# A change to a kernel

A Trainium2 kernel in raw Bass. Each change is traced through the code before it is run; then its result is given, and at the end why.

## The inputs

From the reference program:

~~~python
kernel_name = 'mk_seq_postln_d1_jaxref_r4_cb6094'
_drawn_inputs = setup_inputs
def setup_inputs(seed: int=0):
    np.random.seed(seed)
    _w = jnp.asarray
    def _L0_attn_setup():
        import jax, jax.numpy as jnp
        import numpy as np
        B, T, D = (4, 1024, 256)
        def _rmsnorm(y, w):
            return y * jax.lax.rsqrt(jnp.mean(y * y, axis=-1, keepdims=True) + 1e-06) * w
        key = jax.random.key(seed)
        ks = jax.random.split(key, 6)
        std = np.sqrt(2.0 / D).astype(np.float32)
        return {'x': jax.random.normal(ks[0], (B, T, D), dtype=jnp.float32), 'Wr': jax.random.normal(ks[1], (D, D), dtype=jnp.float32) * std, 'Wk': jax.random.normal(ks[2], (D, D), dtype=jnp.float32) * std, 'Wv': jax.random.normal(ks[3], (D, D), dtype=jnp.float32) * std, 'Wo': jax.random.normal(ks[4], (D, D), dtype=jnp.float32) * std, 'decay': jnp.ones((D,), dtype=jnp.float32) * 0.99, 'ln_w': jnp.ones((D,), dtype=jnp.float32)}
    _L0_attn_in = _L0_attn_setup()
    def _L0_ffn_setup():
        import jax, jax.numpy as jnp
        import numpy as np
        def _binarize(w):
            alpha = jax.lax.stop_gradient(jnp.mean(jnp.abs(w), axis=1, keepdims=True))
            bw = alpha * jnp.sign(w)
            return w + jax.lax.stop_gradient(bw - w)
        key = jax.random.key(seed)
        k1, k2, k3, k4, k5 = jax.random.split(key, 5)
        D, H = (256, 1024)
        x = jax.random.normal(k1, (64, 196, D), dtype=jnp.float32)
        w1 = jax.random.normal(k2, (H, D), dtype=jnp.float32) * 0.02
        b1 = jax.random.normal(k3, (H,), dtype=jnp.float32) * 0.02
        w2 = jax.random.normal(k4, (D, H), dtype=jnp.float32) * 0.02
        b2 = jax.random.normal(k5, (D,), dtype=jnp.float32) * 0.02
        return {'x': x, 'w1': w1, 'b1': b1, 'w2': w2, 'b2': b2}
    _L0_ffn_in = _L0_ffn_setup()
    _d = {'L0_attn_x': _L0_attn_in['x'], 'L0_attn_Wr': _L0_attn_in['Wr'], 'L0_attn_Wk': _L0_attn_in['Wk'], 'L0_attn_Wv': _L0_attn_in['Wv'], 'L0_attn_Wo': _L0_attn_in['Wo'], 'L0_attn_decay': _L0_attn_in['decay'], 'L0_attn_ln_w': _L0_attn_in['ln_w'], 'L0_ffn_w1': _L0_ffn_in['w1'], 'L0_ffn_b1': _L0_ffn_in['b1'], 'L0_ffn_w2': _L0_ffn_in['w2'], 'L0_ffn_b2': _L0_ffn_in['b2']}
    _x0 = _d['L0_attn_x']
    _d['L0_attn_x'] = jax.random.normal(jax.random.fold_in(jax.random.key(seed), 1), (8, 2048, 256), dtype=_x0.dtype)
    del _x0
    return _d
def setup_inputs(seed=0):
    import zlib
    import numpy as np
    out = dict(_drawn_inputs(seed))
    spreads = {'L0_attn_decay': (0.9900000095367432, 0.2), 'L0_attn_ln_w': (1.0, 0.2)}
    factors = {'L0_ffn_b1': 8.0, 'L0_ffn_b2': 2.923}
    for name, (base, spread) in spreads.items():
        noise = np.random.default_rng([zlib.crc32(name.encode()), seed]).standard_normal(out[name].shape)
        drawn = base * np.exp(spread * noise) if base else spread * noise
        out[name] = jnp.asarray(drawn.astype(out[name].dtype))
    for name, factor in factors.items():
        out[name] = (out[name] * factor).astype(out[name].dtype)
    return out
~~~

## The kernel

This version passes the check below. Parts that the changes do not touch are left out, as marked.

~~~python
import concourse.bass as bass
from concourse import mybir
from contextlib import ExitStack
P = 128
def postln_layer_kernel(nc, x, Wr, Wk, Wv, Wo, decay, ln_w, w1, b1, w2, b2, out):
    fp32, fp16, bf16 = mybir.dt.float32, mybir.dt.float16, mybir.dt.bfloat16
    ALU, ACT, AX = mybir.AluOpType, mybir.ActivationFunctionType, mybir.AxisListType
    B, T, D = x.shape
    H = w1.shape[0]
    CH = 512
    CPB = T // CH
    NCH = B * CPB
    TT = CH // P
    DC = D // P
    HC = H // P
# ... lines 16 to 21 left out
    EPS_RMS, EPS_LN = 1e-6, 1e-5
    CLIP_SCALE, LOG_CLIP = 1e-10, 23.025850929940457
    CLIP_DEC = 1e-7
# ... lines 25 to 27 left out
    with ctx:
        def sb(name, shape, dt=fp32):
            return ctx.enter_context(nc.sbuf_tensor(name, shape, dt))
        def sem(name):
            return ctx.enter_context(nc.semaphore(name))
        ident = sb("ident", [P, P])
        ones_col = sb("ones_col", [P, 1])
# ... lines 35 to 37 left out
        proj_hi = sb("proj_hi", [P, 3, DC, D], fp16)
        proj_lo = sb("proj_lo", [P, 3, DC, D], fp16)
        wo_hi = sb("wo_hi", [P, DC, D], fp16)
        wo_lo = sb("wo_lo", [P, DC, D], fp16)
# ... lines 42 to 45 left out
        b2_row = sb("b2_row", [P, TT, D])
        alpha2_row = sb("alpha2_row", [P, TT // 2, D])
        diag = sb("diag", [P, DC, P])
        fold = sb("fold", [P, TT, P // TT])
# ... lines 50 to 52 left out
        x_sq = sb("x_sq", [P, TT, D], bf16)
        hid_scale = sb("hid_scale", [P, 1])
        decay_f = sb("decay_f", [P, DC, CH])
        clip_g = sb("clip_g", [P, DC, T])
        w_inv = sb("w_inv", [P, 3])
        proj_in = sb("proj_in", [P, 3, DC, D])
        wo_in = sb("wo_in", [P, DC, D])
        w1_in = sb("w1_in", [P, HC, D])
        w2_in = sb("w2_in", [P, DC, H])
        w1_sgn = sb("w1_sgn", [P, HC, D], fp16)
        w2_sgn = sb("w2_sgn", [P, DC, H], fp16)
        steps = sb("steps", [P, T])
        rows = sb("rows", [2 * DC + HC, P])
        rows_c = sb("rows_c", [P, 2 * DC + HC])
        lnw_c = rows_c[:, DC:2 * DC]
        b1c = rows_c[:, 2 * DC:2 * DC + HC]
        dec_c = sb("dec_c", [P, 2, DC])
# ... lines 70 to 76 left out
        x_in = [sb(f"x_in{n}", [P, TT, D]) for n in range(CPB)]
        x_scl = sb("x_scl", [P, CPB, 5])
        x_root = sb("x_root", [P, 1])
        x_st = sb("x_st", [P, 2, TT, D], fp16)
        x_t = sb("x_t", [P, 2, TT, DC, P], fp16)
        x_hi, x_lo = x_t[:, 0], x_t[:, 1]
        r_tanh = sb("r_tanh", [P, DC, CH])
        k_sb = sb("k_sb", [P, DC, CH])
        kvg = sb("kvg", [P, DC, CH])
        state = [sb(f"state{n}", [P, DC, CH]) for n in range(2)]
        y = sb("y", [P, DC, CH])
        y_hi = sb("y_hi", [P, DC, CH], fp16)
        y_lo = sb("y_lo", [P, DC, CH], fp16)
# ... lines 90 to 94 left out
        y_sq = sb("y_sq", [P, DC, CH])
        y_sqs = sb("y_sqs", [P, CH])
        ms = sb("ms", [P, TT])
        root = sb("root", [P, TT])
        rms = sb("rms", [P, TT])
        u = sb("u", [P, TT, D])
# ... lines 101 to 106 left out
        res = [sb(f"res{n}", [P, TT, D]) for n in range(CPB)]
        x1_st = sb("x1_st", [P, 2, TT, D], fp16)
        x1_t = sb("x1_t", [P, 2, TT, DC, P], fp16)
        x1_hi, x1_lo = x1_t[:, 0], x1_t[:, 1]
        hid = sb("hid", [P, HC, CH])
        hid_hi = sb("hid_hi", [P, HC, CH], fp16)
        hid_lo = sb("hid_lo", [P, HC, CH], fp16)
# ... lines 114 to 123 left out
        z_t = w1_in[:, 0:TT, :]
        y_second = x1_st[:, :, :, :].rearrange("p s tt d -> p (s tt d)").bitcast(fp32).rearrange(
            "p (c t) -> p c t", c=DC)
        ps_o = ctx.enter_context(nc.psum_tensor("ps_o", [P, 2, CH], fp32))
        ps_f = ctx.enter_context(nc.psum_tensor("ps_f", [P, 2, CH], fp32))
        ps_r = ctx.enter_context(nc.psum_tensor("ps_r", [P, 3, CH], fp32))
        ps_s = ctx.enter_context(nc.psum_tensor("ps_s", [P, CH], fp32))
        f1_bank = [ps_f[:, 0, :], ps_f[:, 1, :], ps_r[:, 2, :]]
        NF = len(f1_bank)
        proj_bank = [ps_o[:, 0, :], ps_o[:, 1, :], ps_f[:, 0, :]]
        o_tok = ps_o[:, :, :].rearrange("p a (b d) -> p (a b) d", d=D)
        z_bank = [t[:, n, 0:D] for t in (ps_o, ps_r) for n in range(2)]
        o_last = ps_r[:, 0:2, :].rearrange("p a (b d) -> p (a b) d", d=D)
        x_bank, x_split = [ps_r[:, 1:3, :], ps_o, ps_f], [(x_hi, x_lo), (x1_hi, x1_lo), (x_hi, x_lo)]
        ps_sums = ps_s[:, 0:TT * TT]
# ... lines 139 to 141 left out
        ps_rows = ps_s[:, P // 2:P // 2 + 2 * DC + HC]
        ps_womax = ps_f[:, 0, 0:2]
        ps_arow = ps_s[:, CH - D:CH]
        w_max_16 = w_max[:, :].bitcast(bf16)[:, 1::2]
        s_proj_in = [sem(f"proj_in_s{n}") for n in range(3)]
        s_wo_in, s_w1_in, s_w2_in = (sem(n) for n in ("wo_in_s", "w1_in_s", "w2_in_s"))
        s_rows_in, s_rows_t, s_rows, s_b2_in = (sem(n) for n in ("rows_in_s", "rows_t_s", "rows_s", "b2_in_s"))
        s_zeroed, s_ident, s_const = sem("zeroed_s"), sem("ident_s"), sem("const_s")
        s_wmax, s_wsum = sem("wmax_s"), sem("wsum_s")
        s_setup_pe, s_setup_ev, s_setup_v, s_setup_a = (sem(n) for n in ("setup_pe", "setup_ev", "setup_v", "setup_a"))
# ... lines 152 to 158 stand in the diff
        s_xscl, s_xun = sem("xscl_s"), sem("xun_s")
        s_xtmp = sem("xtmp_s")
        s_tx, s_xh, s_xl, s_xt = sem("tx_s"), sem("xh_s"), sem("xl_s"), sem("xt_s")
        s_proj, s_r, s_kg, s_kvg = sem("proj_s"), sem("r_s"), sem("kg_s"), sem("kvg_s")
        s_scan, s_y, s_ysq, s_ysqs = sem("scan_s"), sem("y_s"), sem("ysq_s"), sem("ysqs_s")
        s_yq, s_yq2, s_yscl, s_yinv2, s_yh, s_yl = (sem(n) for n in (
            "yq_s", "yq2_s", "yscl_s", "yinv2_s", "yh_s", "yl_s"))
        s_bounds, s_xbounds = sem("bounds_s"), sem("xbounds_s")
        s_sums, s_root = sem("sums_s"), sem("root_s")
        s_fold, s_ypart, s_msall = sem("fold_s"), sem("ypart_s"), sem("msall_s")
        s_o, s_ms, s_rms, s_u = sem("o_s"), sem("ms_s"), sem("rms_s"), sem("u_s")
        s_ust, s_umv, s_uve, s_urstd = sem("ust_s"), sem("umv_s"), sem("uve_s"), sem("urstd_s")
        s_x1, s_t1, s_x1h, s_x1l, s_x1t = sem("x1_s"), sem("t1_s"), sem("x1h_s"), sem("x1l_s"), sem("x1t_s")
        s_hh_odd = sem("hh_odd_s")
        s_issued = sem("issued_s")
        s_f1, s_gelu, s_hh, s_hl = sem("f1_s"), sem("gelu_s"), sem("hh_s"), sem("hl_s")
        s_f2, s_zmul, s_x1b, s_zadd = sem("f2_s"), sem("zmul_s"), sem("x1b_s"), sem("zadd_s")
        s_diag, s_arow = sem("diag_s"), sem("arow_s")
        s_hidden, s_hread, s_row = sem("hidden_s"), sem("hidden_read_s"), sem("alpha2_row_s")
        s_xsq, s_xroot = sem("xsq_s"), sem("xroot_s")
        s_zst, s_zmv, s_zve, s_zrstd, s_zout = sem("zst_s"), sem("zmv_s"), sem("zve_s"), sem("zrstd_s"), sem("zout_s")
        s_zlast = sem("zlast_s")
        s_uneg, s_ushift = sem("uneg_s"), sem("ushift_s")
        s_zneg, s_zshift = sem("zneg_s"), sem("zshift_s")
        s_stored = [sem(f"stored_s{n}") for n in range(CPB)]
# ... lines 184 to 194 left out
        def banks(t):
            return t.rearrange("p a (b d) -> p (a b) d", d=D)
        def tile_groups(left):
            n = HC // 2 if left > 2 else 1
            return [slice(h, h + n) for h in range(0, HC, n)]
        POOL_TILES = [[2, 3], [1, 3, 5, 6]]
        ACT_TILES = [[h for h in range(HC) if h not in tiles] for tiles in POOL_TILES]
        pairs = [slice(h, h + 2) for h in range(0, HC, 2)]
        block = ctx.enter_context(nc.Block())
        @block.sync
# ... lines 205 to 210 stand in the diff
            load(1, 0, 1)
            sp.dma_start(wo_in[:, :, :], Wo.rearrange("(c p) d -> p c d", p=P)).then_inc(s_wo_in, 16)
            sp.dma_start(w1_in[:, :, :], w1.rearrange("(c p) d -> p c d", p=P)).then_inc(s_w1_in, 16)
            sp.dma_start(w2_in[:, :, :], w2.rearrange("(c p) h -> p c h", p=P)).then_inc(s_w2_in, 16)
            load(2, 0, 2)
            for n in range(CPB):
                sp.sem_inc(s_stored[n], 16)
            sp.sem_inc(s_zout, TT)
            sp.sem_inc(s_xt, 16)
            sp.sem_inc(s_x1t, 16)
            sp.sem_inc(s_zadd, 1)
            sp.dma_start(b2_row[:, :, :], b2.rearrange("(o n d) -> o n d", o=1, n=1).to_broadcast(
                [P, TT, D])).then_inc(s_b2_in, 16)
            load(3, 0, 3)
            sp.wait_ge(s_sgn, 1)
            sp.dma_start(w1T[:, :, :, :].rearrange("p hc dc t -> p (hc dc) t"),
                         w1_sgn[:, :, :].rearrange("p hc d -> p (hc d)"), transpose=True).then_inc(s_w1T, 16)
            sp.wait_ge(s_sgn2, 1)
            sp.dma_start(w2T[:, :, :, :].rearrange("p dc hc t -> p (dc hc) t"),
                         w2_sgn[:, :, :].rearrange("p dc h -> p (dc h)"), transpose=True).then_inc(s_w2T, 16)
            def transpose(dst, src):
                return sp.dma_start(dst[:, :, :, :, :].rearrange("p s tt dc t -> p (s tt dc) t"),
                                    src[:, :, :, :].rearrange("p s tt d -> p (s tt d)"), transpose=True)
            def step(i, b, j, left):
                if left > 4:
                    sp.wait_ge(s_u, TT * i + TT)
                    load(i + 4, b + 1, j)
                if left > 2:
                    sp.wait_ge(s_x1l, i + 2)
                    sp.wait_ge(s_f1, HC * i + HC)
                    sp.sem_inc(s_issued, 1)
                    transpose(x1_t, x1_st).then_inc(s_x1t, 16)
                if left > 3:
                    sp.wait_ge(s_xl, i + 4)
                    sp.wait_ge(s_proj, 6 * i + 18)
                    sp.sem_inc(s_issued, 1)
                    transpose(x_t, x_st).then_inc(s_xt, 16)
                if left == 1:
                    for part in (slice(0, 2), slice(2, 3), slice(3, TT)):
                        if part.stop <= TT // 2:
                            sp.wait_ge(s_zout, TT * i + TT + part.stop)
                        else:
                            sp.wait_ge(s_zlast, part.stop - TT // 2)
                        sp.dma_start(out_v[i][:, part], res[j][:, part, :]).then_inc(s_stored[j], 16)
            steps_of(sp, lambda: None, step)
            for n in range(CPB):
                sp.wait_ge(s_stored[n], 16 + 16 * B + (32 if n == CPB - 1 else 0))
        @block.tensor
        def _(pe):
            def transposes(dst, src, c, tts=range(TT)):
                for tt in tts:
                    for dc in range(DC):
                        last = nc.tensor.transpose(banks(dst)[:, tt, dc * P:(dc + 1) * P],
                                                   src[:, tt, dc * P:(dc + 1) * P], ident[:, :])
                return last
# ... lines 266 to 271 left out
            def R(c, first, looped=True, ecs=range(DC), slot=0, ms=range(3)):
# ... lines 273 to 277 left out
                for ec in ecs:
                    for m in ms:
# ... lines 280 to 292 left out
                        for w, xx in ((proj_hi, x_split[slot][0]), (proj_hi, x_split[slot][1]),
                                      (proj_lo, x_split[slot][0])):
                            if first and not ec and not m and n == DC:
                                pe.wait_ge(s_xl, c + 1)
                            if first and not ec and n == 2 * DC:
                                pe.wait_ge(s_setup_ev, m + 1)
                            for dc in range(DC):
                                last = nc.tensor.matmul(ps_r[:, m, :], w[:, m, dc, ec * P:(ec + 1) * P],
                                                        xx[:, :, dc, :], start=(n == 0), stop=(n == 3 * DC - 1))
# ... lines 302 to 316 stand in the diff
                elif k == 1:
                    pe.wait_ge(s_u, TT)
                def high(tt):
                    for dc in range(DC):
                        for n, w in enumerate((wo_hi, wo_lo)):
                            nc.tensor.matmul(dst[:, tt, :], y_hi[:, dc, tt * P:(tt + 1) * P], w[:, dc, :],
                                             start=(dc == 0 and n == 0), stop=False)
                def low(tt):
                    for dc in range(DC):
                        last = nc.tensor.matmul(dst[:, tt, :], y_lo[:, dc, tt * P:(tt + 1) * P], wo_hi[:, dc, :],
                                                start=False, stop=(dc == DC - 1))
                    return last
# ... lines 329 to 337 left out
            def T1(c, j, first):
                if not first:
                    pe.wait_ge(s_gelu, HC * c)
                for tt in range(TT):
                    pe.wait_ge(s_x1, TT * c + tt + 1)
                    last = transposes(ps_f[:, :, :], res[j], c, (tt,))
                last.then_inc(s_t1, 1)
            def F1(c, left, tiles=range(HC), moved=False, gates=2, sums_of=None):
# ... lines 346 to 349 left out
                for hc in tiles:
# ... lines 351 to 356 left out
                    if sums_of is not None:
                        pe.wait_ge(s_yq, sums_of + 1)
                        if left > 3:
                            pe.wait_ge(s_xtmp, sums_of + 3)
                    for dc in range(DC):
                        for n, xx in enumerate((x1_hi, x1_lo)):
                            last = nc.tensor.matmul(f1_bank[hc % NF], w1T[:, hc, dc, :],
                                                    xx[:, :, dc, :], start=(dc == 0 and n == 0),
                                                    stop=(dc == DC - 1 and n == 1))
                            if dc == DC - 1 and n == 1:
                                last.then_inc(s_f1, 1)
                            if sums_of is not None and dc == DC - 1 and n == 0:
                                sum_rows(sums_of)
# ... lines 370 to 376 left out
            def sum_bounds(c, left):
                pe.wait_ge(s_ysq, 2 * c + 2)
# ... lines 379 to 382 left out
                if left > 3:
                    pe.wait_ge(s_xtmp, c + 2)
# ... lines 385 to 390 left out
            def F2(c, left, pieces):
# ... lines 392 to 396 left out
                for tiles, hcs in pieces:
                    for hc in hcs:
                        if tiles[0] == 0:
                            pe.wait_ge(s_hl, HC * c + hc + 1)
                        for tt in tiles:
                            for n, hh in enumerate((hid_hi, hid_lo)):
                                last = nc.tensor.matmul(o_tok[:, tt, :], hh[:, hc, tt * P:(tt + 1) * P],
                                                        w2T[:, :, hc, :], start=(hc == 0 and n == 0),
                                                        stop=(hc == HC - 1 and n == 1))
                    if tiles[-1] % 2:
                        last.then_inc(s_f2, 1)
            def F2_last(c):
                pe.wait_ge(s_zmul, 2 * c)
                def products(tt, hcs):
                    for hc in hcs:
                        pe.wait_ge(s_hl, HC * c + hc + 1)
                        for n, hh in enumerate((hid_hi, hid_lo)):
                            last = nc.tensor.matmul(z_bank[tt], hh[:, hc, tt * P:(tt + 1) * P], w2T[:, :, hc, :],
                                                    start=(hc == 0 and n == 0), stop=(hc == HC - 1 and n == 1))
                        if hc == HC - 1:
                            last.then_inc(s_f2, 1)
# ... lines 418 to 428 left out
            def alpha2_to_row():
                pe.wait_ge(s_diag, 1)
                for dc in range(DC):
                    last = nc.tensor.matmul(ps_arow[:, dc * P:(dc + 1) * P], ones_sq[:, :], diag[:, dc, :],
                                            start=True, stop=True)
                last.then_inc(s_arow, 1)
            def proj_transposes(n):
                pe.wait_ge(s_proj_in[n], 16)
                for dc in range(DC):
                    for ec in range(DC):
                        last = nc.tensor.transpose(proj_bank[n][:, dc * D + ec * P:dc * D + (ec + 1) * P],
                                                   proj_in[:, n, ec, dc * P:(dc + 1) * P], ident[:, :])
                last.then_inc(s_setup_pe, 1)
            def wo_transposes():
                pe.wait_ge(s_wo_in, 16)
                for dc in range(DC):
                    for ec in range(DC):
                        last = nc.tensor.transpose(ps_f[:, 1, dc * D + ec * P:dc * D + (ec + 1) * P],
                                                   wo_in[:, ec, dc * P:(dc + 1) * P], ident[:, :])
                last.then_inc(s_setup_pe, 1)
            def prologue():
                n = 2 * DC + HC
                pe.wait_ge(s_ident, 1)
                pe.wait_ge(s_rows_in, 48)
                nc.tensor.transpose(ps_rows, rows[:, :], ident[0:n, 0:n]).then_inc(s_rows_t, 1)
# ... lines 454 to 458 left out
                pe.wait_ge(s_xtmp, 1)
# ... lines 460 to 465 left out
                R(0, True, looped=False, ecs=(0,), ms=(0,))
                pe.wait_ge(s_wscl, 2)
                sum_wmax(ps_wmax[:, 2:3], 2, 1, 3)
                R(0, True, looped=False, ecs=(0,), ms=(1,))
                R(0, True, looped=False, ecs=(0,), ms=(2,))
                pe.wait_ge(s_wscl, 3)
                sum_xbound(1)
                wo_transposes()
                TX(1, 0, 1, True, slot=1)
                sum_wmax(ps_womax, 3, 2, 5)
                R(0, True, looped=False, ecs=(1,))
                R(1, False, looped=False, ecs=(0,), slot=1)
# ... lines 478 to 483 stand in the diff
                idle_products(ps_f[:, 1, :], 6)
                R(2, False, looped=False, ecs=(1,), slot=2, ms=range(2))
                T1(0, 0, True)
                R(2, False, looped=False, ecs=(1,), slot=2, ms=(2,))
                pe.wait_ge(s_ms, 1)
                sum_wmax(ps_wmax[:, 5:6], 5, 1, 6)
                sum_bounds(1, NCH)
# ... lines 491 to 495 left out
                pe.wait_ge(s_ms, 2)
                idle_products(ps_s, 8)
                pe.wait_ge(s_xtmp, 4)
                alpha2_to_row()
                pe.wait_ge(s_w2T, 16)
            def step(i, b, j, left):
# ... lines 502 to 512 left out
                if left > 2:
                    pe.wait_ge(s_ms, i + 2)
# ... lines 515 to 527 left out
        def _(act):
# ... lines 529 to 533 left out
            def r_gates(c, j, ecs=range(DC)):
                act.wait_ge(s_xun, c + 1)
                for ec in ecs:
                    act.wait_ge(s_proj, 6 * c + 3 * ec + 3)
                    nc.scalar.activation(r_tanh[:, ec, :], ps_r[:, 2, :], ACT.Tanh,
                                         scale=x_scl[:, j, 4:5]).then_inc(s_r, 1)
            def ysq(c, ecs=range(DC), y=y):
                for ec in ecs:
                    act.wait_ge(s_y, 2 * c + ec + 1)
                    nc.scalar.activation(y_sq[:, ec, :], y[:, ec, :], ACT.Square,
                                         accum_out=bounds[:, ec:ec + 1]).then_inc(s_ysq, 1)
# ... lines 545 to 583 left out
                act.dma_start(out_v[c], res[j][:, :, :]).then_inc(s_stored[j], 16)
            def norm2(c, j, last=False):
                act.wait_ge(s_zshift, c + 1)
                for tt in range(TT // 2 if last else TT):
                    nc.scalar.activation(res[j][:, tt, :], res[j][:, tt, :], ACT.Identity,
                                         bias=z_shift[:, tt:tt + 1], scale=z_rstd[:, tt:tt + 1]).then_inc(s_zout, 1)
            def hh(c, part):
# ... lines 591 to 599 stand in the diff
            nc.scalar.activation(dec_c[:, 1, :], dec_c[:, 0, :], ACT.Ln).then_inc(s_setup_a, 1)
            act.wait_ge(s_const, 1)
            nc.scalar.activation(warm[:, :], ones_col[:, :], ACT.Exp)
            def proj_split_hi(n):
                act.wait_ge(s_setup_pe, n + 1)
                act.wait_ge(s_wscl, n + 1)
# ... lines 606 to 612 stand in the diff
            def wo_split_hi():
                act.wait_ge(s_setup_pe, 4)
                act.wait_ge(s_lnw, 1)
                for dc in range(DC):
                    nc.scalar.activation(wo_hi[:, dc, :], ps_f[:, 1, dc * D:(dc + 1) * D], ACT.Copy,
                                         scale=lnw_scl[:, dc:dc + 1]).then_inc(s_wo_hi, 1)
            def signs(src, dst, landed, done_s):
                act.wait_ge(landed, 16)
                nc.scalar.activation(dst[:, :, :], src[:, :, :], ACT.Sign).then_inc(done_s, 1)
            def alphas1():
                act.wait_ge(s_w1_in, 16)
                for hc in range(HC):
                    nc.scalar.activation(w1_in[:, hc, :], w1_in[:, hc, :], ACT.Abs,
# ... lines 626 to 635 left out
            def prologue():
                xh(0, 0)
                proj_split_hi(0)
                clip_table(0)
                proj_split_hi(1)
                clip_table(1)
                proj_split_hi(2)
                xsq(1, 0, 1)
                r_gates(0, 0, (0,))
# ... lines 645 to 652 stand in the diff
                r_gates(1, 1, (0,))
                yh(0)
                xh(2, 2, slot=2)
                clip_table(3)
# ... lines 657 to 663 stand in the diff
                r_gates(2, 2, (0,))
                act.wait_ge(s_sgn2, 1)
                alphas2()
                x1h(0, 1)
                ysq(1, (1,), y=y_second)
                r_gates(2, 2, (1,))
                act.wait_ge(s_ready, 1)
# ... lines 671 to 684 left out
            def second_part(i, b, j, left):
                hh(i, tile_groups(left)[1])
                r_gates(i + 2, (j + 2) % CPB, (0,))
                norm1(i + 1, b + (j + 1) // CPB, (j + 1) % CPB)
                x1h_rows(i + 1, (j + 1) % CPB)
                r_gates(i + 2, (j + 2) % CPB, (1,))
                if left > 3:
                    xh_rows(i + 3, (j + 3) % CPB)
            def step(i, b, j, left):
# ... lines 694 to 706 left out
                elif left > 1:
# ... lines 708 to 711 left out
                    for part in tile_groups(left - 1):
                        if part.start > 3 or left == 2:
                            gelu(i + 1, range(part.start, part.stop))
                        if part.start in ACT_TILES[left == 2]:
                            hh(i + 1, part)
# ... lines 717 to 725 left out
        def _(dve):
# ... lines 727 to 731 left out
            def take_xbound(c, j):
                dve.wait_ge(s_xbounds, c + 1)
                nc.vector.tensor_scalar(x_scl[:, j, 1:2], ps_bounds[:, DC:DC + 1], TINY, 1.0 / TOP ** 2, ALU.max,
                                        ALU.mult).then_inc(s_xtmp, 1)
            def take_bounds(c, xj=None):
                dve.wait_ge(s_bounds, c + 1)
                nc.vector.tensor_reduce(y_q[:, 0:1], ps_bounds[:, 0:DC], AX.X, ALU.add).then_inc(s_yq, 1)
                if xj is not None:
                    nc.vector.tensor_scalar(x_scl[:, xj, 1:2], ps_bounds[:, DC:DC + 1], TINY, 1.0 / TOP ** 2, ALU.max,
                                            ALU.mult).then_inc(s_xtmp, 1)
                dve.wait_ge(s_yq, c + 1)
                nc.vector.tensor_scalar(y_q[:, 1:2], y_q[:, 0:1], 1.0 / YTOP ** 2, TINY, ALU.mult,
                                        ALU.max).then_inc(s_yq2, 1)
            def kvs(c, j, ec, between=None):
                dve.wait_ge(s_xun, c + 1)
                dve.wait_ge(s_proj, 6 * c + 3 * ec + 1)
                nc.vector.scalar_tensor_tensor(out=k_sb[:, ec, :], in0=ps_r[:, 0, :], scalar=x_scl[:, j, 2:3],
                                               in1=clip_g[:, ec, j * CH:(j + 1) * CH], op0=ALU.mult,
# ... lines 750 to 757 left out
            def scans(c, j, ec, y=y):
                dve.wait_ge(s_kvg, DC * c + ec + 1)
                dve.wait_ge(s_r, DC * c + ec + 1)
                first = state[(j + 1) % 2][:, ec, CH - 1:CH] if j % CPB else 0.0
                nc.vector.tensor_tensor_scan(state[j % 2][:, ec, :], decay_f[:, ec, :], kvg[:, ec, :], first,
                                             ALU.mult, ALU.add).then_inc(s_scan, 1)
                dve.wait_ge(s_scan, 2 * c + ec + 1)
                nc.vector.scalar_tensor_tensor(out=y[:, ec, :], in0=r_tanh[:, ec, :], scalar=1.0,
                                               in1=state[j % 2][:, ec, :], op0=ALU.add,
                                               op1=ALU.mult).then_inc(s_y, 1)
            def yl(c, y=y):
                dve.wait_ge(s_yh, c + 1)
                nc.vector.scalar_tensor_tensor(out=y_lo[:, :, :], in0=y[:, :, :], scalar=y_scl[:, :],
# ... lines 771 to 777 stand in the diff
            def mean_sq(c):
                dve.wait_ge(s_sums, c + 1)
# ... lines 780 to 787 stand in the diff
                    dve.wait_ge(s_x1, TT * c)
                for tt in range(TT):
                    if tt % 2 == 0:
                        dve.wait_ge(s_o, 2 * c + tt // 2 + 1)
                    nc.vector.scalar_tensor_tensor(out=u[:, tt, :], in0=src[:, tt, :], scalar=rms[:, tt:tt + 1],
                                                   in1=x_in[j][:, tt, :], op0=ALU.mult,
                                                   op1=ALU.add).then_inc(s_u, 1)
# ... lines 795 to 821 left out
            def hl(c, part, tail=None, first=False):
                if first:
                    dve.wait_ge(s_hh, part.stop)
                elif tail is None:
                    dve.wait_ge(s_hh, HC * c + (HC // 2 if part.stop <= HC // 2 else HC))
                elif part.start in POOL_TILES[tail]:
                    dve.wait_ge(s_hh_odd,  len(POOL_TILES[0]) * tail + POOL_TILES[tail].index(part.start) + 1)
                else:
                    dve.wait_ge(s_hh, HC * (NCH - 2) + len(ACT_TILES[0]) * tail +
                                ACT_TILES[tail].index(part.start) + 1)
                nc.vector.scalar_tensor_tensor(out=hid_lo[:, part, :], in0=hid[:, part, :], scalar=hid_scale[:, :],
                                               in1=hid_hi[:, part, :], op0=ALU.mult,
                                               op1=ALU.subtract).then_inc(s_hl, part.stop - part.start)
# ... lines 835 to 839 left out
            def zadd(c, j):
                dve.wait_ge(s_zmul, 2 * c + 2)
                dve.wait_ge(s_x1b, 16 * c + 16)
                nc.vector.tensor_tensor(res[j][:, :, :], z_t[:, :, :], res[j][:, :, :], ALU.add).then_inc(s_zadd, 1)
            def z_last(c, j):
                dve.wait_ge(s_x1b, 16 * c + 16)
                dve.wait_ge(s_zneg, c)
                for tts in ((0, 1), (2,), (3,)):
# ... lines 848 to 851 left out
                    for tt in tts:
                        dve.wait_ge(s_zmul, 2 * c + tt + 1)
                        nc.vector.tensor_tensor(res[j][:, tt, :], z_t[:, tt, :], res[j][:, tt, :],
                                                ALU.add).then_inc(s_zadd, 1)
# ... lines 856 to 878 left out
            chain = sem("dve_setup_chain")
# ... lines 880 to 888 left out
            def proj_scale(n):
                dve.wait_ge(s_wsum, n + 1)
                link(nc.vector.tensor_scalar(w_inv[:, n:n + 1], ps_wmax[:, n:n + 1], TINY, 1.0 / TOP, ALU.max, ALU.mult))
                nc.vector.reciprocal(w_scl[:, n:n + 1], w_inv[:, n:n + 1]).then_inc(s_wscl, 1)
            def proj_split_lo(n):
                dve.wait_ge(s_proj_hi, n + 1)
                nc.vector.scalar_tensor_tensor(out=proj_lo[:, n].rearrange("p c e -> p (c e)"), in0=proj_bank[n],
# ... lines 896 to 901 stand in the diff
            dve.wait_ge(s_fold, 1)
            nc.vector.tensor_scalar(quarter[:, :, :], quarters[:, :].rearrange("p (o q) -> p o q", o=1).to_broadcast(
                [P, TT, TT]), 1.0 / D, None, ALU.mult)
            nc.vector.tensor_reduce(fold[:, 0, :], ident[:, :].rearrange("p (q t) -> p t q", q=TT), AX.X,
                                    ALU.add).then_inc(s_fold, 1)
            def clip_logs(n):
                dve.wait_ge(s_const, 1)
                dve.wait_ge(s_setup_a, 2)
                part = slice(n * CH, (n + 1) * CH)
# ... lines 911 to 920 stand in the diff
                                           accum_out=bounds[:, DC:DC + 1]).then_inc(s_xsq, 1)
            proj_maximum(0)
            take_xbound(0, 0)
            clip_logs(0)
            proj_scale(0)
            proj_maximum(1)
            xl(0, 0)
            proj_scale(1)
            proj_split_lo(0)
            proj_maximum(2)
            clip_logs(1)
            proj_split_lo(1)
# ... lines 933 to 940 stand in the diff
                nc.vector.tensor_reduce(w_max[:, 3:4], wo_in[:, :, :], AX.XY, ALU.max,
# ... lines 942 to 947 stand in the diff
                link(nc.vector.tensor_scalar(w_max[:, 3:4], w_max[:, 3:4], w_max[:, 4:5], 1.0 / TOP, ALU.mult,
                                             ALU.mult))
                nc.vector.tensor_copy(wo_inv[:, :], w_max[:, 3:4])
                link(nc.vector.reciprocal(w_scl[:, 3:4], w_max[:, 3:4]))
                nc.vector.tensor_scalar(lnw_scl[:, :], lnw_c[:, :], w_scl[:, 3:4], None, ALU.mult).then_inc(s_lnw, 1)
            def wo_split_lo():
                dve.wait_ge(s_wo_hi, DC)
                for dc in range(DC):
                    last = nc.vector.scalar_tensor_tensor(out=wo_lo[:, dc, :], in0=ps_f[:, 1, dc * D:(dc + 1) * D],
                                                          scalar=lnw_scl[:, dc:dc + 1], in1=wo_hi[:, dc, :],
                                                          op0=ALU.mult, op1=ALU.subtract)
                last.then_inc(s_setup_v, 1)
            def hidden_bound():
                dve.wait_ge(s_alpha, HC)
                dve.wait_ge(s_rows, 1)
                link(nc.vector.scalar_tensor_tensor(out=hid_bound[:, 0, :], in0=b1c[:, :], scalar=-1.0,
                                                    in1=b1c[:, :], op0=ALU.mult, op1=ALU.max))
                link(nc.vector.tensor_tensor(hid_bound[:, 1, :], hid_bound[:, 0, :], alpha1[:, :], ALU.add))
                nc.vector.tensor_reduce(w_max[:, 5:6], hid_bound[:, 1, :], AX.X, ALU.max).then_inc(s_wmax, 1)
                nc.vector.tensor_scalar_mul(f1_scale[:, :], alpha1[:, :], 1.0 / (D * X1S)).then_inc(s_ready, 1)
# ... lines 968 to 970 left out
                dve.wait_ge(s_hread, 1)
                link(nc.vector.reciprocal(w_scl[:, 5:6], w_max[:, 5:6]))
                nc.vector.tensor_scalar_mul(hid_scale[:, :], w_scl[:, 5:6], HTOP).then_inc(s_ready, 1)
                dve.wait_ge(s_alpha, HC + DC)
                nc.vector.tensor_scalar(alpha2[:, :], alpha2[:, :], w_max[:, 5:6], 1.0 / (H * HTOP), ALU.mult,
                                        ALU.mult).then_inc(s_hidden, 1)
            def prologue():
# ... lines 978 to 984 stand in the diff
                wo_scale()
# ... lines 986 to 999 stand in the diff
                dve.wait_ge(s_exp, 3 * DC)
                kvs(2, 2, 0)
                norm1(0, 0, 0)
                scans(1, 1, 1, y_second)
                hidden_bound()
                x1l(0)
# ... lines 1006 to 1014 stand in the diff
                kvs(2, 2, 1)
                norm1(1, 0, 1)
                hl(0, pairs[1], first=True)
                hl(0, pairs[2], first=True)
                x1l_rows(1, 1)
                hl(0, pairs[3], first=True)
                scans(2, 2, 1)
                dve.wait_ge(s_row, TT // 2)
            def first_part(i, b, j, left):
                parts = tile_groups(left)
                if left == 2:
                    for part in parts[:2]:
                        hl(i, part, 0)
                residual1(i + 1, (j + 1) % CPB, o_tok if left > 2 else o_last)
                if left > 2:
                    ustats(i + 1)
                    kvs(i + 2, (j + 2) % CPB, 0, between=lambda: hl(i, pairs[0]))
                    for part in pairs[1:]:
                        hl(i, part)
# ... lines 1034 to 1037 left out
                else:
                    ustats(i + 1)
                    for part in parts[2:]:
                        hl(i, part, 0)
                    zstats(i - 1, (j - 1) % CPB)
                    x1l(i + 1)
            def step(i, b, j, left):
# ... lines 1045 to 1052 left out
                if left > 2:
                    block_sums(i + 2)
                if left > 1:
                    zadd(i, j)
                if left > 2:
                    yl(i + 2)
                    mean_sq(i + 2)
# ... lines 1060 to 1066 left out
                if left == 2:
                    for part in tile_groups(left - 1):
                        hl(i + 1, part, 1)
            steps_of(dve, prologue, step)
        @block.gpsimd
        def _(pool):
            def scales(c, j):
                pool.wait_ge(s_xtmp, c + 1)
                nc.gpsimd.tensor_tensor(x_scl[:, j, 0:1], x_scl[:, j, 1:2], neg_half[:, 0:1], ALU.pow).then_inc(s_xscl, 1)
            def unscales(c, j):
# ... lines 1077 to 1079 left out
                nc.gpsimd.tensor_tensor(x_scl[:, j, 2:5], w_inv[:, :],
                                        x_root[:, :].to_broadcast([P, 3]), ALU.mult).then_inc(s_xun, 1)
            def x1b(c, j):
# ... lines 1083 to 1085 left out
                pool.dma_start(res[j][:, :, :], b2_row[:, :, :], accum_op=ALU.add).then_inc(s_x1b, 16)
            def y_scale(c):
                pool.wait_ge(s_yq2, c + 1)
                nc.gpsimd.tensor_tensor(y_roots[:, :], y_q[:, 1:2].to_broadcast([P, 2]), halves[:, :],
# ... lines 1090 to 1093 left out
            def ysqs(c):
                pool.wait_ge(s_ysq, 2 * c + 2)
                nc.gpsimd.tensor_tensor(y_sqs[:, :], y_sq[:, 0, :], y_sq[:, 1, :], ALU.add).then_inc(s_ysqs, 1)
            def diagonal():
                pool.wait_ge(s_hidden, 1)
                for dc in range(DC):
                    last = nc.gpsimd.tensor_scalar(diag[:, dc, :], ident[:, :], alpha2[:, dc:dc + 1], 1.0, ALU.mult,
                                                   ALU.mult)
                last.then_inc(s_diag, 1)
            def root_rms(c):
                pool.wait_ge(s_ms, c + 1)
                nc.gpsimd.tensor_tensor(root[:, :], ms[:, :], neg_half[:, :], ALU.pow).then_inc(s_root, 1)
                pool.wait_ge(s_root, c + 1)
                pool.wait_ge(s_yinv2, c + 1)
                nc.gpsimd.tensor_tensor(rms[:, :], root[:, :], y_inv[:, :].to_broadcast([P, TT]),
                                        ALU.mult).then_inc(s_rms, 1)
            def root_u(c, shifted=False):
                pool.wait_ge(s_umv, TT * c + TT)
                stand_alone(pool)
                nc.gpsimd.tensor_scalar(u_ve[:, :], u_mv[:, :, 1], EPS_LN, 1.0, ALU.add, ALU.mult).then_inc(s_uve, 1)
# ... lines 1114 to 1120 left out
            def hh_odd(c, part):
                pool.wait_ge(s_gelu, HC * c + part.stop)
                nc.gpsimd.tensor_scalar(hid_hi[:, part, :], hid[:, part, :], hid_scale[:, :], 1.0, ALU.mult,
                                        ALU.mult).then_inc(s_hh_odd, 1)
            def root_z(c):
# ... lines 1126 to 1128 left out
                nc.gpsimd.tensor_scalar(z_ve[:, :], z_mv[:, :, 1], EPS_LN, 1.0, ALU.add, ALU.mult).then_inc(s_zve, 1)
# ... lines 1130 to 1135 left out
            def root_z_half(c, half):
                cols = slice(2 * half, 2 * half + 2)
# ... lines 1138 to 1140 left out
                nc.gpsimd.tensor_scalar(z_ve[:, cols], z_mv[:, cols, 1], EPS_LN, 1.0, ALU.add,
# ... lines 1142 to 1152 left out
            nc.gpsimd.memset(ones_col[:, :], 1.0)
# ... lines 1154 to 1156 left out
            nc.gpsimd.memset(neg_one[:, :], -1.0)
            nc.gpsimd.memset(halves[:, 0:1], -0.5)
            nc.gpsimd.memset(halves[:, 1:2], 0.5)
            pool.wait_ge(s_zeroed, 1)
            nc.gpsimd.affine_select(out=ident[:, :], in_=ident[:, :], compare_op=ALU.not_equal, fill=1.0, base=0,
                                    pattern=[[-1, P]], channel_multiplier=1).then_inc(s_ident, 1)
            nc.gpsimd.memset(log_clip[:, :], LOG_CLIP)
# ... lines 1164 to 1189 stand in the diff
                diagonal()
                root_rms(1)
                unscales(3, 3)
                pool.wait_ge(s_b2_in, 16)
                x1b(0, 0)
                root_u(1, True)
            def step(i, b, j, left):
                if left == 2:
                    x1b(i + 1, (j + 1) % CPB)
                if left > 2:
                    ysqs(i + 2)
# ... lines 1201 to 1204 left out
                if left in (2, 3):
                    for h in POOL_TILES[left == 2]:
                        hh_odd(i + 1, slice(h, h + 1))
# ... lines 1208 to 1243 left out
~~~

## The check

Each version is built for the chip and then run in the instruction-level simulator with its race detector on. The run must end, and the outputs must be finite and agree with the reference within bounds. A version can fail by a data race, a semaphore race, a deadlock, NaN or inf, wrong values, a read of memory that it has not written, or a refusal by the build. The simulator fills memory that was never written with NaN and refuses most reads of bytes that still belong to an earlier tile.

## Change 1, to the kernel above

~~~diff
--- before.py
+++ after.py
@@ -152,7 +152,7 @@
         s_sgn, s_sgn2, s_ready = sem("sgn_s"), sem("sgn2_s"), sem("weights_ready_s")
         s_w1T, s_w2T = sem("w1T_s"), sem("w2T_s")
         s_winv, s_wscl, s_proj_hi, s_alpha = sem("winv_s"), sem("wscl_s"), sem("proj_hi_s"), sem("alpha_s")
-        s_clip, s_exp = sem("clip_s"), sem("exp_s")
+        s_clip, s_exp, s_clip_late = sem("clip_s"), sem("exp_s"), sem("clip_late_s")
         s_lnw, s_wo_hi = sem("lnw_s"), sem("wo_hi_s")
         s_passed = [sem("passed_pool_s"), sem("passed_dve_s")]
         s_x_in = [sem(f"x_in_s{n}") for n in range(CPB)]
@@ -205,6 +205,9 @@
         def _(sp):
             def load(c, b, j):
                 sp.dma_start(x_in[j][:, :, :], x_v[c]).then_inc(s_x_in[j], 16)
+            for row, w in ((0, decay), (DC, ln_w), (2 * DC, b1)):
+                n = HC if row == 2 * DC else DC
+                sp.dma_start(rows[row:row + n, :], w.rearrange("(c p) -> c p", p=P)).then_inc(s_rows_in, 16)
             load(0, 0, 0)
             for n, w in enumerate((Wk, Wv, Wr)):
                 sp.dma_start(proj_in[:, n], w.rearrange("(c p) d -> p c d", p=P)).then_inc(s_proj_in[n], 16)
@@ -302,15 +305,23 @@
                                 n += 1
                         last.then_inc(s_proj, 1)
             def sum_rows(c):
-                pe.wait_ge(s_ypart, c + 1)
+                pe.wait_ge(s_ypart, c - 1)
                 nc.tensor.matmul(ps_sums, fold[:, :, :].rearrange("p q t -> p (q t)"),
                                  y_part[:, :, :].rearrange("p tt q -> p (tt q)"), start=True,
                                  stop=True).then_inc(s_sums, 1)
+            def sum_squares(c):
+                pe.wait_ge(s_yq, c + 1)
+                pe.wait_ge(s_xtmp, c + 3)
+                for tt in range(TT):
+                    for dc in range(DC):
+                        last = nc.tensor.matmul(ps_sums[:, tt:tt + 1], y_sq[:, dc, tt * P:(tt + 1) * P],
+                                                ones_col[:, :], start=(dc == 0), stop=(dc == DC - 1))
+                last.then_inc(s_sums, 1)
             def O(c, k, last_chunk=False):
                 dst = o_last if last_chunk else o_tok
                 pe.wait_ge(s_yq, c + 1)
-                if k < 2:
-                    sum_rows(c)
+                if k == 1:
+                    sum_squares(c)
                 pe.wait_ge(s_yh, c + 1)
                 if k >= 2 and not last_chunk:
                     pe.wait_ge(s_zmul, 2 * c - 2)
@@ -478,6 +489,7 @@
                 sum_bounds(0, NCH)
                 pe.wait_ge(s_setup_v, 2)
                 TX(2, 0, 2, True, slot=2)
+                sum_squares(0)
                 R(1, False, looped=False, ecs=(1,), slot=1)
                 O(0, 0)
                 R(2, False, looped=False, ecs=(0,), slot=2)
@@ -591,9 +603,6 @@
                 act.wait_ge(s_gelu, HC * c + part.stop)
                 nc.scalar.activation(hid_hi[:, part, :], hid[:, part, :], ACT.Copy,
                                      scale=hid_scale[:, :]).then_inc(s_hh, part.stop - part.start)
-            for row, w in ((0, decay), (DC, ln_w), (2 * DC, b1)):
-                n = HC if row == 2 * DC else DC
-                act.dma_start(rows[row:row + n, :], w.rearrange("(c p) -> c p", p=P)).then_inc(s_rows_in, 16)
             act.wait_ge(s_rows, 1)
             nc.scalar.activation(dec_c[:, 0, :], rows_c[:, 0:DC], ACT.Sigmoid).then_inc(s_setup_a, 1)
             act.wait_ge(s_setup_v, 1)
@@ -606,7 +615,10 @@
                 nc.scalar.activation(proj_hi[:, n].rearrange("p c e -> p (c e)"), proj_bank[n], ACT.Copy,
                                      scale=w_scl[:, n:n + 1]).then_inc(s_proj_hi, 1)
             def clip_table(n):
-                act.wait_ge(s_clip, DC * n + DC)
+                if n < 2:
+                    act.wait_ge(s_clip, DC * n + DC)
+                else:
+                    act.wait_ge(s_clip_late, DC * n - DC)
                 for dc in range(DC):
                     part = clip_g[:, dc, n * CH:(n + 1) * CH]
                     nc.scalar.activation(part, part, ACT.Exp, bias=log_clip[:, :]).then_inc(s_exp, 1)
@@ -645,8 +657,8 @@
                 clip_table(2)
                 xh(1, 1, slot=1)
                 signs(w1_in, w1_sgn, s_w1_in, s_sgn)
+                r_gates(0, 0, (1,))
                 xsq(2, 0, 2)
-                r_gates(0, 0, (1,))
                 wo_split_hi()
                 ysq(0, (0,))
                 ysq(0, (1,))
@@ -657,7 +669,7 @@
                 nc.scalar.activation(warm[:, :], ones_col[:, :], ACT.Gelu)
                 r_gates(1, 1, (1,))
                 signs(w2_in, w2_sgn, s_w2_in, s_sgn2)
-                act.wait_ge(s_ysqs, 1)
+                act.wait_ge(s_sums, 1)
                 ysq(1, (0,), y=y_second)
                 xsq(3, 0, 3, looped=True)
                 alphas1()
@@ -771,7 +783,7 @@
                                                in1=y_hi[:, :, :], op0=ALU.mult,
                                                op1=ALU.subtract).then_inc(s_yl, 1)
             def block_sums(c):
-                dve.wait_ge(s_ysqs, c + 1)
+                dve.wait_ge(s_ysqs, c - 1)
                 nc.vector.tensor_reduce(y_part[:, :, :].rearrange("p tt q -> p (tt q)"),
                                         y_sqs[:, :].rearrange("p (b t) -> p b t", t=P // TT), AX.X, ALU.add,
                                         apply_transpose=True).then_inc(s_ypart, 1)
@@ -780,8 +792,12 @@
                 nc.vector.scalar_tensor_tensor(out=ms_all[:, :, :], in0=ps_sums.rearrange("p (tt q) -> p tt q", q=TT),
                                                scalar=4.0 * EPS_RMS * D, in1=quarter[:, :, :], op0=ALU.add,
                                                op1=ALU.mult).then_inc(s_msall, 1)
-                dve.wait_ge(s_msall, c + 1)
+                dve.wait_ge(s_msall, c - 1)
                 nc.vector.tensor_reduce(ms[:, :], ms_all[:, :, :], AX.X, ALU.add).then_inc(s_ms, 1)
+            def mean_first(c):
+                dve.wait_ge(s_sums, c + 1)
+                nc.vector.tensor_scalar(ms[:, :], ps_sums[:, 0:TT], 1.0 / D, 4.0 * EPS_RMS, ALU.mult,
+                                        ALU.add).then_inc(s_ms, 1)
             def residual1(c, j, src=o_tok, first=False):
                 dve.wait_ge(s_rms, c + 1)
                 if not first:
@@ -896,6 +912,10 @@
                                                scalar=w_scl[:, n:n + 1],
                                                in1=proj_hi[:, n].rearrange("p c e -> p (c e)"), op0=ALU.mult,
                                                op1=ALU.subtract).then_inc(s_setup_ev, 1)
+            dve.wait_ge(s_rows_t, 1)
+            nc.vector.tensor_copy(rows_c[:, :], ps_rows).then_inc(s_rows, 1)
+            dve.wait_ge(s_setup_a, 1)
+            nc.vector.tensor_scalar_max(dec_c[:, 0, :], dec_c[:, 0, :], CLIP_DEC).then_inc(s_setup_v, 1)
             dve.wait_ge(s_ident, 1)
             nc.vector.tensor_reduce(quarters[:, :], ident[:, :].rearrange("p (q t) -> p q t", q=TT), AX.X,
                                     ALU.add).then_inc(s_fold, 1)
@@ -911,10 +931,6 @@
                 for dc in range(DC):
                     nc.vector.tensor_scalar(clip_g[:, dc, part], steps[:, part], dec_c[:, 1, dc:dc + 1], -LOG_CLIP,
                                             ALU.mult, ALU.min).then_inc(s_clip, 1)
-            dve.wait_ge(s_rows_t, 1)
-            nc.vector.tensor_copy(rows_c[:, :], ps_rows).then_inc(s_rows, 1)
-            dve.wait_ge(s_setup_a, 1)
-            nc.vector.tensor_scalar_max(dec_c[:, 0, :], dec_c[:, 0, :], CLIP_DEC).then_inc(s_setup_v, 1)
             dve.wait_ge(s_x_in[0], 16)
             nc.vector.scalar_tensor_tensor(out=x_sq[:, :, :], in0=x_in[0][:, :, :], scalar=1.0, in1=x_in[0][:, :, :],
                                            op0=ALU.mult, op1=ALU.mult,
@@ -933,8 +949,6 @@
             proj_scale(2)
             dve.wait_ge(s_wscl, 3)
             nc.vector.tensor_scalar_mul(w_inv[:, 2:3], w_inv[:, 2:3], 0.5).then_inc(s_winv, 1)
-            clip_logs(2)
-            proj_split_lo(2)
             def wo_maxima():
                 dve.wait_ge(s_wo_in, 16)
                 dve.wait_ge(s_rows, 1)
@@ -942,6 +956,8 @@
                                         apply_absolute_value=True).then_inc(s_wmax, 1)
                 nc.vector.tensor_reduce(w_max[:, 4:5], lnw_c[:, :], AX.X, ALU.max,
                                         apply_absolute_value=True).then_inc(s_wmax, 1)
+            wo_maxima()
+            proj_split_lo(2)
             def wo_scale():
                 dve.wait_ge(s_wsum, 4)
                 link(nc.vector.tensor_scalar_max(w_max[:, 3:5], ps_womax, TINY_ROOT))
@@ -978,7 +994,6 @@
                 dve.wait_ge(s_exp, DC)
                 kvs(0, 0, 0)
                 take_xbound(1, 1)
-                wo_maxima()
                 scans(0, 0, 0)
                 xl(1, 1, slot=1)
                 kvs(0, 0, 1)
@@ -986,14 +1001,12 @@
                 scans(0, 0, 1)
                 wo_split_lo()
                 take_bounds(0, 2)
-                clip_logs(3)
                 dve.wait_ge(s_exp, 2 * DC)
                 kvs(1, 1, 0)
                 scans(1, 1, 0, y_second)
-                block_sums(0)
+                mean_first(0)
                 yl(0)
                 xl(2, 2, slot=2)
-                mean_sq(0)
                 kvs(1, 1, 1)
                 residual1(0, 0, first=True)
                 ustats(0)
@@ -1006,9 +1019,8 @@
                 take_bounds(1, 3)
                 hidden_scale()
                 scans(2, 2, 0)
-                block_sums(1)
                 yl(1, y_second)
-                mean_sq(1)
+                mean_first(1)
                 hl(0, pairs[0], first=True)
                 residual1(1, 1)
                 ustats(1)
@@ -1164,26 +1176,32 @@
             nc.gpsimd.iota(steps[:, :], [[1, T]], base=0, channel_multiplier=0,
                            allow_small_or_imprecise_dtypes=True).then_inc(s_const, 1)
             pool.wait_ge(s_const, 1)
-            pool.wait_ge(s_fold, 2)
-            nc.gpsimd.tensor_copy(fold[:, 1:TT, :], fold[:, 0:1, :].to_broadcast([P, TT - 1, P // TT]))
             pool.wait_ge(s_setup_v, 1)
             for dc in range(DC):
                 nc.gpsimd.tensor_scalar(decay_f[:, dc, :], steps[:, 0:CH], 0.0, dec_c[:, 0, dc:dc + 1],
                                         ALU.mult, ALU.add)
             scales(0, 0)
+            pool.wait_ge(s_fold, 2)
+            nc.gpsimd.tensor_copy(fold[:, 1:TT, :], fold[:, 0:1, :].to_broadcast([P, TT - 1, P // TT]))
+            def clip_logs_late(n):
+                pool.wait_ge(s_setup_a, 2)
+                part = slice(n * CH, (n + 1) * CH)
+                for dc in range(DC):
+                    nc.gpsimd.tensor_scalar(clip_g[:, dc, part], steps[:, part], dec_c[:, 1, dc:dc + 1], -LOG_CLIP,
+                                            ALU.mult, ALU.min).then_inc(s_clip_late, 1)
+            clip_logs_late(2)
             pool.wait_ge(s_winv, 1)
             unscales(0, 0)
             def prologue():
                 scales(1, 1)
                 unscales(1, 1)
-                ysqs(0)
+                clip_logs_late(3)
                 y_scale(0)
                 y_unscale(0)
                 scales(2, 2)
                 unscales(2, 2)
                 root_rms(0)
                 root_u(0)
-                ysqs(1)
                 y_scale(1)
                 y_unscale(1)
                 scales(3, 3)
~~~

### Trace

1. Inventory of the hunks, in diff order.
 - New semaphore `s_clip_late`.
 - The `rows` DMAs move from the ACT queue to the front of SP.
 - `sum_rows` waits `s_ypart >= c - 1`. New `sum_squares` writes `ps_sums[:, 0:TT]` in bank `ps_s`. `O` calls it for `k == 1`, and the prologue calls `sum_squares(0)` directly.
 - `clip_table` waits on `s_clip_late` for n = 2, 3.
 - ACT runs `r_gates(0, 0, (1,))` before `xsq(2, 0, 2)`, and `ysq(1, (0,))` waits `s_sums >= 1`.
 - `block_sums` and the `s_msall` wait shift by 2. New `mean_first`.
 - The `rows_c` copy and the `dec_c` clip move earlier on VectorE, as does `wo_maxima`. `clip_logs(2)` and `clip_logs(3)` leave VectorE.
 - Pool gains `clip_logs_late` for 2 and 3, loses `ysqs(0)` and `ysqs(1)`, and copies `fold` later.

2. Rows load. Three DMAs each add 16, and the PE waits `s_rows_in` for 48, the full total, so no partial count is mistaken for data. The chain is `s_rows_t`, the VectorE copy, `s_rows`, ACT Sigmoid (`s_setup_a` 1), the VectorE clip (`s_setup_v` 1), then Ln (`s_setup_a` 2). The only outside input is `s_ident`, which Pool raises after `s_zeroed`; its setter is in lines left out, and the diff does not touch it. The copy still precedes the `x_sq` instruction on VectorE. No cycle appears.

3. Values of `sum_squares`. For each tt, dc = 0 has `start` and dc = 1 has `stop`, so each two-matmul group closes before the next begins. By the Trainium skill's PSUM page a `first_mm` clears the bits of the whole bank and not its data; with one group open at a time, columns 0 to 3 keep their sums. The stationary operand is `y_sq[:, dc, 128 tokens]` and the moving one is `ones_col` [128, 1], so partition t of column tt holds the sum over 256 channels for that token. `mean_first` gives sum / D + 4·EPS. The old path gave (sum + 4·EPS·D) / D by way of `quarter`. The values and the token layout that `rms[:, tt:tt + 1]` needs agree.

4. Operands of `sum_squares(0)`. `sum_bounds(0)` has already waited `s_ysq >= 2`, so both halves of `y_sq` exist. `ones_col` is memset on Pool ahead of the `affine_select` that raises `s_ident`, which the PE awaited; each Pool core runs its own 16 partitions in order.

5. Bank `ps_s` at c = 0. `take_bounds(0, 2)` reads `ps_bounds` twice, raising `s_yq` to 1 and `s_xtmp` to 3; the waits are exactly 1 and 3. Afterwards the PE runs `R(1)`, `O(0, 0)`, `R(2)`, idle products in `ps_f`, and T1, none in `ps_s`, until `pe.wait_ge(s_ms, 1)`. So `mean_first(0)` has finished reading before `sum_wmax(ps_wmax[:, 5:6], ...)`.

6. Can `sum_squares(0)` hang? It needs `s_yq` 1, from VectorE after `wo_split_lo`, which needs nothing from the later `R(1, ecs=(1,))`. `mean_first(0)` follows `kvs(1, 1, 0)` and `scans(1, 1, 0)`, which use `R(1, ecs=(0,))`, issued earlier. This order runs.

7. Chunk 1: the waits before `sum_squares(1)` are `s_yq >= 2` and `s_xtmp >= 4`, both raised in `take_bounds(1, 3)`. The old `sum_rows(1)` waited `s_ypart >= 2`, hence a `block_sums(1)` that came after `hidden_scale()` on VectorE. `hidden_scale` reads the result of `sum_wmax(ps_wmax[:, 5:6], 5, 1, 6)`. Could the PE write `ps_s` while VectorE reads `ps_wmax`? The skill's PSUM page makes that a collision if both are in one bank and quadrant. The placement of `ps_wmax` is in omitted lines 139 to 141, and the read is in 968 to 970. VectorE then does `dve.wait_ge(s_hread, 1)`, so a dedicated "hidden_read" semaphore marks that read as done, rather than the local `link`. Any PE wait on it would stand in omitted lines 491 to 495, around `O(1, 1)`. The printed waits alone do not close this; the printed lines do not establish a race either.

8. After `sum_squares(1)`, `pe.wait_ge(s_ms, 2)` holds `idle_products(ps_s, 8)` until `mean_first(1)` has read the bank. Writing `ms` for chunk 1 follows `residual1(0)`, which waited `s_rms >= 1`, so Pool had finished reading the old `ms`.

9. Overwrite of `y_sq`. `ysq(1, (0,))` waits `s_sums >= 1`, the completion of the last matmul reading `y_sq`; that also covers `bounds`, read earlier on the PE. For `ysq(2)`, earlier ACT work that feeds on `norm1(1)` would give the order, since `norm1(1)` depends on `s_rms` 2, `s_ms` 2 and `s_sums` 2. The exact step lines are left out.

10. Shifted counts. `ysqs(2)` is now the first: `s_ysqs` 1, and `block_sums(2)` waits 1. `s_ypart` becomes 1 and `sum_rows(2)` waits 1. `s_msall` becomes 1 and is awaited at 1. A middle chunk, c = 10, has 9 increments against 9. The last, c = 31, has 30 against 30. `s_sums` and `s_ms` still count every chunk: 1 and 2 from the new code, then 3 at c = 2. The `fold` copy precedes `ysqs(2)` on Pool, so it precedes `sum_rows(2)`.

11. Clip tables. Pool raises `s_clip_late` to 2 for n = 2 and 4 for n = 3; the waits are 2·2−2 = 2 and 2·3−2 = 4. VectorE still gives `s_clip` 2 and 4 for n = 0, 1. `steps` is covered by `s_const`, and `dec_c[:, 1]` by `s_setup_a >= 2`. Operands are SBUF fp32, with a pointer scalar and an immediate as in `decay_f`; only `ALU.min` is new on Pool here, and the Trainium skill does not say that it is barred. `clip_logs_late(3)` precedes `y_scale(0)` and waits on nothing unfinished, so `yh(0)`, then `clip_table(3)`, can proceed.

12. `wo_maxima` earlier: columns 3 and 4 of `w_max` are disjoint from columns 0 to 2 that the PE may be reading, and `s_wmax` still runs 4, 5 after the three projections. `proj_split_lo(2)` still raises `s_setup_ev` 3 before `ps_womax` in `ps_f` is written, since `R(0, ..., ms=(2,))` waited for it. `r_gates(0, 0, (1,))` needs `s_proj` 6, from a PE stretch whose printed lines do not ask for `xsq(2)`.

13. Weighing. Counts, values, operand lifetimes and order all close on printed lines except step 7. The riskiest new access is the `sum_squares(1)` write to `ps_s` beside the `ps_wmax` read. `s_yq` and `s_xtmp` close the bounds reads, while `s_hread` is the likely guard for the rest. The forecast is a pass, with a PSUM race as the main alternative.

Verdict before the run: it passes the check (chance of passing: 66 in 100).

### Result

The version passed the check. It also gave the right result on a Trainium2 chip.

## Why change 1 passed

A near version failed with a data race:

~~~text
PsumBankConflict: PSUM bank conflict (core 0): PE WRITE(ps_s) and the earlier DVE READ(ps_s) both use PSUM bank 7, partitions 0-31, and nothing orders them: the earlier instruction is DVE instruction #46 and engine PE is only synchronized with DVE instructions through #45.
[cut]
~~~

From that version to this one:

~~~diff
--- before.py
+++ after.py
@@ -312,5 +312,5 @@
             def sum_squares(c):
                 pe.wait_ge(s_yq, c + 1)
-                pe.wait_ge(s_ysq, 2 * c + 2)
+                pe.wait_ge(s_xtmp, c + 3)
                 for tt in range(TT):
                     for dc in range(DC):
@@ -657,6 +657,7 @@
                 clip_table(2)
                 xh(1, 1, slot=1)
+                signs(w1_in, w1_sgn, s_w1_in, s_sgn)
+                r_gates(0, 0, (1,))
                 xsq(2, 0, 2)
-                r_gates(0, 0, (1,))
                 wo_split_hi()
                 ysq(0, (0,))
@@ -666,5 +667,4 @@
                 xh(2, 2, slot=2)
                 clip_table(3)
-                signs(w1_in, w1_sgn, s_w1_in, s_sgn)
                 nc.scalar.activation(warm[:, :], ones_col[:, :], ACT.Gelu)
                 r_gates(1, 1, (1,))
~~~

The tightest place is `sum_squares`, which now writes `ps_sums` in `ps_s` straight after VectorE has read the bounds. `take_bounds` reads `ps_bounds` twice. The `tensor_reduce` raises `s_yq`, and the following `tensor_scalar` raises `s_xtmp`. Waiting on `s_yq` therefore covers the first read only.

The near version waited on `s_yq` and `s_ysq`; the latter only says that ACT has written `y_sq`. Its message names a PE write of `ps_s` against a DVE read of `ps_s`, with PE synchronized only through #45 while the read is #46. Likely #45 is the reduce and #46 the `tensor_scalar`; the message does not name them.

This version replaces that wait with `pe.wait_ge(s_xtmp, c + 3)`. `take_xbound(0, 0)` and `take_xbound(1, 1)` give 1 and 2, `take_bounds(0, 2)` gives 3 and `take_bounds(1, 3)` gives 4. The waits are 3 and 4, so each covers the second read. Dropping `s_ysq` loses nothing, because `sum_bounds` already waits `2 * c + 2`.

The rule, from the Trainium skill's PSUM page and the message, is that two engines need ordering per bank and quadrant, even on different columns. The previous `sum_rows` waited on `s_ypart`, raised by `block_sums`, which VectorE issued after both reads.

The trace in hindsight. Step 5 decided it: it counted two reads of `ps_bounds` and matched `s_yq` 1 and `s_xtmp` 3; step 7 gave 2 and 4 for chunk 1.

Step 13 is false in "all close on printed lines except step 7": step 9 also left the `ysq(2)` overwrite open, saying "The exact step lines are left out".

Step 7 rested on left-out lines for the place of `ps_wmax`, its read and any PE wait on `s_hread`. The simulator pass shows no conflict found there, without showing which line orders it. Step 11 had no skill support for `ALU.min` on Pool; the build, and the right result on the chip, settle that.

To carry over. When a new matmul writes a PSUM bank that VectorE has just read in several instructions, check that what the PE waits on covers the last read (its own semaphore, or that of a later VectorE compute instruction, as `s_ypart` was), not merely the first, even where the columns differ.
